# A change to a kernel

A Trainium2 kernel in Tile for eight cores. Each change is traced through the code before it is run; then its result is given, and at the end why.

## The reference

~~~python
import numpy as np
import jax
import jax.numpy as jnp
def _softmax(x, axis=-1):
    return jax.nn.softmax(x, axis=axis)
def _gelu(x):
    return jax.nn.gelu(x, approximate=True)
def _silu(x):
    return jax.nn.silu(x)
def _sigmoid(x):
    return jax.nn.sigmoid(x)
def _layernorm(x, axis=-1, eps=1e-05):
    m = jnp.mean(x, axis=axis, keepdims=True)
    v = jnp.var(x, axis=axis, keepdims=True)
    return (x - m) / jnp.sqrt(v + eps)
def _scatter_add(tgt, idx, src, axis=0):
    return tgt.at[idx].add(src)
def _segment_sum(src, seg, n):
    return jax.ops.segment_sum(src, seg, n)
kernel_name = 'mk_sandwich_d1_jaxref_r2_cc0a2e'
def setup_float32(seed: int=0):
    np.random.seed(seed)
    _w = jnp.asarray
    def _L0_attn_setup():
        import jax, jax.numpy as jnp
        import numpy as np
        B, S, D = (8, 1024, 512)
        key = jax.random.key(0)
        x = jax.random.normal(key, (B, S, D), dtype=jnp.float32)
        return {'x': x}
    _L0_attn_in = _L0_attn_setup()
    def _L0_ffn_setup():
        import jax, jax.numpy as jnp
        import numpy as np
        NUM_EXPERTS = 8
        TOP_K = 2
        D_MODEL = 512
        EXPERT_CAP = 256
        B, S = (4, 1024)
        key = jax.random.key(0)
        ks = jax.random.split(key, 4)
        scale = 1.0 / np.sqrt(D_MODEL)
        x = jax.random.normal(ks[0], (B, S, D_MODEL), dtype=jnp.float32)
        gate_w = jax.random.normal(ks[1], (D_MODEL, NUM_EXPERTS), dtype=jnp.float32) * scale
        w1 = jax.random.normal(ks[2], (NUM_EXPERTS, D_MODEL, EXPERT_CAP), dtype=jnp.float32) * scale
        b1 = jnp.zeros((NUM_EXPERTS, EXPERT_CAP), dtype=jnp.float32)
        w2 = jax.random.normal(ks[3], (NUM_EXPERTS, EXPERT_CAP, D_MODEL), dtype=jnp.float32) * (1.0 / np.sqrt(EXPERT_CAP))
        b2 = jnp.zeros((NUM_EXPERTS, D_MODEL), dtype=jnp.float32)
        return {'x': x, 'gate_w': gate_w, 'w1': w1, 'b1': b1, 'w2': w2, 'b2': b2}
    _L0_ffn_in = _L0_ffn_setup()
    _d = {'L0_attn_x': _L0_attn_in['x'], 'L0_ffn_gate_w': _L0_ffn_in['gate_w'], 'L0_ffn_w1': _L0_ffn_in['w1'], 'L0_ffn_b1': _L0_ffn_in['b1'], 'L0_ffn_w2': _L0_ffn_in['w2'], 'L0_ffn_b2': _L0_ffn_in['b2']}
    _x0 = _d['L0_attn_x']
    _d['L0_attn_x'] = jax.random.normal(jax.random.fold_in(jax.random.key(0), 1), (8, 1024, 512), dtype=_x0.dtype)
    del _x0
    return _d
def reference_float32(L0_attn_x, L0_ffn_gate_w, L0_ffn_w1, L0_ffn_b1, L0_ffn_w2, L0_ffn_b2):
    def _L0_attn_ref(x):
        import jax, jax.numpy as jnp
        import numpy as np
        B, S, D = (8, 1024, 512)
        scores = jnp.einsum('bid,bjd->bij', x, x)
        attn = jax.nn.softmax(scores, axis=1)
        context = jnp.einsum('bij,bjd->bid', attn, x)
        return context
    def _L0_ffn_ref(x, gate_w, w1, b1, w2, b2):
        import jax, jax.numpy as jnp
        import numpy as np
        NUM_EXPERTS = 8
        TOP_K = 2
        D_MODEL = 512
        EXPERT_CAP = 256
        B, S = (4, 1024)
        Bx, Sx, D = x.shape
        xt = x.reshape(-1, D)
        gates = jax.nn.softmax(xt @ gate_w, axis=-1)
        topk_g, topk_i = jax.lax.top_k(gates, TOP_K)
        tok_w = topk_g.sum(axis=-1)
        sel = (topk_i[:, :, None] == jnp.arange(NUM_EXPERTS)[None, None, :]).any(axis=1)
        h = jax.nn.gelu(jnp.einsum('nd,edh->enh', xt, w1) + b1[:, None, :], approximate=False)
        y = jnp.einsum('enh,ehd->end', h, w2) + b2[:, None, :]
        out = jnp.einsum('end,ne,n->nd', y, sel.astype(x.dtype), tok_w)
        return out.reshape(Bx, Sx, D)
    x = L0_attn_x
    x = x + _layernorm(_L0_attn_ref(_layernorm(x, axis=-1)), axis=-1)
    x = x + _layernorm(_L0_ffn_ref(_layernorm(x, axis=-1), L0_ffn_gate_w, L0_ffn_w1, L0_ffn_b1, L0_ffn_w2, L0_ffn_b2), axis=-1)
    return x
_drawn_inputs = setup_float32
def setup_float32(seed=0):
    import zlib
    import numpy as np
    out = dict(_drawn_inputs(seed))
    spreads = {'L0_ffn_b1': (0.0, 0.1), 'L0_ffn_b2': (0.0, 0.1)}
    factors = {}
    for name, (base, spread) in spreads.items():
        noise = np.random.default_rng([zlib.crc32(name.encode()), seed]).standard_normal(out[name].shape)
        drawn = base * np.exp(spread * noise) if base else spread * noise
        out[name] = jnp.asarray(drawn.astype(out[name].dtype))
    for name, factor in factors.items():
        out[name] = (out[name] * factor).astype(out[name].dtype)
    return out
def setup_inputs():
    return {k: jnp.asarray(v).astype(jnp.bfloat16) for k, v in setup_float32(0).items()}
def reference(**inputs):
    out = reference_float32(**{k: v.astype(jnp.float32) for k, v in inputs.items()})
    return jax.tree.map(lambda v: v.astype(jnp.bfloat16), out)
~~~

## The kernel

This version passes the check below.

~~~python
import contextlib
import concourse.bass as bass
from concourse import mybir
from concourse.libnrt import (
    PhysicalAddress,
    get_dma_mask_from_physical,
    logical_to_physical_core_id,
)
from concourse.masks import make_identity
ACT = mybir.ActivationFunctionType
ALU = mybir.AluOpType
AX = mybir.AxisListType
ET = mybir.EngineType
BF = mybir.dt.bfloat16
F32 = mybir.dt.float32
I32 = mybir.dt.int32
U32 = mybir.dt.uint32
EPS = 1e-5
NE = 8
D = 512
NT = 8
def input_shard_spec():
    return {"L0_attn_x": (("core_a", "core_b", "hbm"), None, None)}
def kernel(tc, ins, outs):
    nc = tc.nc
    x, gw = ins["L0_attn_x"], ins["L0_ffn_gate_w"]
    w1, b1, w2, b2 = ins["L0_ffn_w1"], ins["L0_ffn_b1"], ins["L0_ffn_w2"], ins["L0_ffn_b2"]
    out = outs[0]
    V, A, G, T, S = nc.vector, nc.scalar, nc.gpsimd, nc.tensor, nc.sync
    groups = [[0, 1], [2, 3, 4], [5, 6, 7]]
    onchip = (0, 2)
    group_of = {i: n for n, g in enumerate(groups) for i in g}
    with (
        tc.tile_pool(name="const", bufs=1) as cp,
        tc.tile_pool(name="big", bufs=1) as bp,
        tc.tile_pool(name="work", bufs=3) as wp,
        tc.tile_pool(name="small", bufs=4) as sp,
        tc.tile_pool(name="dram", bufs=1, space=bass.MemoryType.DRAM) as dp,
        tc.psum_pool(name="ps1", bufs=1) as ps1,
        contextlib.ExitStack() as pools,
    ):
        recv = bp.tile([128, 7, NT, D], BF, name="recv")
        xs = bp.tile([128, NT, D], BF, name="xs")
        gws = cp.tile([128, 4, NE], BF, name="gws")
        b1s = cp.tile([128, NE, 2], BF, name="b1s")
        w1s = bp.tile([128, NE * 1024], BF, name="w1s")
        w2s = bp.tile([128, NE * 1024], BF, name="w2s")
        b2B = bp.tile([128, NE * D], BF, name="b2B")
        xg = [dp.tile([NE * 128, D], BF, name=f"xg{g}") for g in range(len(groups))]
        yg = [dp.tile([NE * 128, D], BF, name=f"yg{g}") for g in range(len(groups))]
        zt = cp.tile([128, D], BF, name="zt")
        G.memset(zt[:], 0.0)
        for t in range(NT):
            S.dma_start(out=xs[:, t, :], in_=x[0, t * 128:(t + 1) * 128, :])
        with nc.allow_non_contiguous_dma("small weights"):
            S.dma_start(out=gws[:], in_=gw.rearrange("(k p) e -> p k e", p=128))
            S.dma_start(out=b1s[:], in_=b1.rearrange("e (c p) -> p e c", p=128))
        x1 = bp.tile([128, NT, D], F32, name="x1")
        xT = x1[:, 0:4].rearrange("p a b -> p (a b)").bitcast(BF).rearrange("p (k t) -> p k t", k=4)
        for h in range(2):
            S.dma_start_transpose(out=xT[:, :, h * 512:(h + 1) * 512], in_=x[0, h * 512:(h + 1) * 512, :])
        def zero(g):
            S.dma_start(out=xg[g][0:1024, :].rearrange("(p r) d -> p r d", p=128),
                        in_=zt[:].unsqueeze(1).to_broadcast([128, 8, D]))
        for g in range(3):
            zero(g)
        for e in range(NE):
            S.dma_start(out=w1s[:, e * 1024:(e + 1) * 1024].rearrange("p (k h) -> p k h", k=4),
                        in_=w1[e].rearrange("(k p) h -> p k h", p=128))
        for e in range(NE):
            S.dma_start(out=w2s[:, e * 1024:(e + 1) * 1024].rearrange("p (c d) -> p c d", c=2),
                        in_=w2[e].rearrange("(c p) d -> p c d", p=128))
        S.dma_start(out=b2B[:], in_=b2[:, :].flatten().partition_broadcast(128))
        A.preload_act_table_set("natural_log_exp_and_others")
        eps = cp.tile([128, 1], F32, name="eps")
        G.memset(eps[:], EPS)
        ident = cp.tile([128, 128], BF, name="ident")
        make_identity(nc, ident[:])
        neg_half = cp.tile([128, 8], F32, name="neg_half")
        G.memset(neg_half[:], -0.5)
        ones_b = cp.tile([128, 128], BF, name="ones_b")
        G.memset(ones_b[:], 1.0)
        xnT = bp.tile([128, 4, 1024], BF, name="xnT")
        P = bp.tile([128, NT, 1024], BF, name="P")
        vhi = bp.tile([128, NT, D], BF, name="vhi")
        xth = xnT[:].rearrange("p k (a b) -> p (k a) b", a=2)
        ob = vhi
        mv0 = cp.tile([128, NT, 2], F32, name="mv0")
        r0 = cp.tile([128, NT], F32, name="r0")
        nb0 = cp.tile([128, NT], F32, name="nb0")
        xG = cp.tile([128, NT, NE], F32, name="xG")
        vG = cp.tile([128, NT, 2, NE], BF, name="vG")
        banks = [ps1.tile([128, 512], F32, name=f"bank{i}") for i in range(2)]
        turns = {"t": 0, "m": 0, "s": 0, "c": 0}
        def tp_turn(bank=None):
            turns["t"] += 1
            b = bank if bank is not None else turns["t"] % 2
            o = turns["t"] // 2 % 2 * 256 if bank is None else 0
            v = banks[b][:, o:o + 256]
            return v.bitcast(BF).rearrange("p (k c) -> p k c", k=4)
        def h_turn():
            turns["m"] += 1
            o = turns["m"] // 2 % 2 * 256
            return banks[turns["m"] % 2][:, o:o + 256].rearrange("p (a b) -> p a b", b=128)
        def m_turn(n, w, bank=None):
            if bank is not None:
                turns["c"] += 1
                o = 256 + turns["c"] % 8 * 32
                return banks[bank][:, o:o + n * w].rearrange("p (a b) -> p a b", b=w)
            turns["s"] += 1
            o = turns["s"] // 2 % 8 * 64
            return banks[turns["s"] % 2][:, o:o + n * w].rearrange("p (a b) -> p a b", b=w)
        def stats(mv, src):
            st = sp.tile([128, 6], F32, name="st")
            V.bn_stats(st[:], src)
            V.bn_aggr(mv, st[:])
        def norm_pair(t0):
            p2 = slice(t0, t0 + 2)
            V.scalar_tensor_tensor(nb0[:, p2], mv0[:, p2, 0], -1.0, r0[:, p2], ALU.mult, ALU.mult)
            for t in (t0, t0 + 1):
                xn = wp.tile([128, D], BF, name="xn")
                if t % 2 == 0:
                    V.tensor_scalar(xn[:], xs[:, t, :], mv0[:, t, 0:1], r0[:, t:t + 1], ALU.subtract, ALU.mult)
                else:
                    A.activation(xn[:], xs[:, t, :], ACT.Identity, bias=nb0[:, t:t + 1], scale=r0[:, t:t + 1])
                tp = tp_turn()
                for k in range(4):
                    T.transpose(tp[:, k, :], xn[:, k * 128:(k + 1) * 128], ident[:])
                A.copy(xnT[:, :, t * 128:(t + 1) * 128], tp)
        with tc.manual_schedule(engines={ET.DVE}):
            for t0 in range(0, NT, 2):
                for t in (t0, t0 + 1):
                    stats(mv0[:, t, :], xs[:, t, :])
                ve = sp.tile([128, 2], F32, name="ve")
                G.tensor_scalar(ve[:], mv0[:, t0:t0 + 2, 1], EPS, None, ALU.add)
                G.tensor_tensor(r0[:, t0:t0 + 2], ve[:], neg_half[:, 0:2], ALU.pow)
                if t0 >= 2:
                    norm_pair(t0 - 2)
            norm_pair(NT - 2)
        upper = cp.tile([128, 128], BF, name="upper")
        G.affine_select(upper[:], ones_b[:], pattern=[[1, 128]], compare_op=ALU.is_gt, fill=0.0,
                        base=0, channel_multiplier=-1)
        iota8 = cp.tile([128, NE], F32, name="iota8")
        G.iota(iota8[:], pattern=[[1, NE]], base=0, channel_multiplier=0,
               allow_small_or_imprecise_dtypes=True)
        row = cp.tile([128, 1], F32, name="row")
        G.iota(row[:], pattern=[[1, 1]], base=-128, channel_multiplier=1, allow_small_or_imprecise_dtypes=True)
        b1f = cp.tile([128, NE * 2], F32, name="b1f")
        G.tensor_copy(b1f[:], b1s[:].rearrange("p e c -> p (e c)"))
        gmp = m_turn(1, NE)[:, 0]
        for k in range(4):
            T.matmul(gmp, lhsT=ones_b[:], rhs=gws[:, k, :], start=(k == 0), stop=(k == 3))
        gm = cp.tile([128, NE], F32, name="gm")
        V.tensor_scalar(gm[:], gmp, 1.0 / D, None, ALU.mult)
        gc = cp.tile([128, 4, NE], F32, name="gc")
        V.tensor_tensor(gc[:], gws[:], gm[:].unsqueeze(1).to_broadcast([128, 4, NE]), ALU.subtract)
        gcb = cp.tile([128, 4, 2, NE], BF, name="gcb")
        V.tensor_copy(gcb[:, :, 0, :], gc[:])
        V.tensor_tensor(gcb[:, :, 1, :], gc[:], gcb[:, :, 0, :], ALU.subtract)
        scores_pool = contextlib.ExitStack()
        ps2 = scores_pool.enter_context(tc.psum_pool(name="ps2", bufs=3))
        for j in range(NT):
            s = ps2.tile([128, 2, 512], F32, name="s")
            mh = sp.tile([128, 2], F32, name="mh")
            for h in range(2):
                for k in range(4):
                    T.matmul(s[:, h, :], lhsT=xnT[:, k, j * 128:(j + 1) * 128],
                             rhs=xnT[:, k, h * 512:(h + 1) * 512], start=(k == 0), stop=(k == 3))
                V.reduce_max(mh[:, h:h + 1], s[:, h, :], axis=AX.X, negate=True)
            nm = sp.tile([128, 1], F32, name="nm")
            V.tensor_tensor(nm[:], mh[:, 0:1], mh[:, 1:2], ALU.min)
            sm = sp.tile([128, 1], F32, name="sm")
            A.activation(P[:, j, :], s[:].rearrange("p a b -> p (a b)"), ACT.Exp, bias=nm[:], accum_out=sm[:])
            a = sp.tile([128, 1], F32, name="a")
            V.reciprocal(a[:], sm[:])
            V.tensor_mul(a[:], a[:], r0[:, j:j + 1])
            eng = G if j < 5 else V
            eng.tensor_scalar(vhi[:, j, :], xs[:, j, :], mv0[:, j, 0:1], a[:], ALU.subtract, ALU.mult)
            xgp = m_turn(2, NE)
            for k in range(4):
                T.matmul(xgp.rearrange("p a b -> p (a b)"), lhsT=xT[:, k, j * 128:(j + 1) * 128],
                         rhs=gcb[:, k].rearrange("p a b -> p (a b)"), start=(k == 0), stop=(k == 3))
            V.tensor_copy(xG[:, j, :], xgp[:, 0])
            V.tensor_tensor(xG[:, j, :], xG[:, j, :], xgp[:, 1], ALU.add)
            vg = sp.tile([128, NE], F32, name="vg")
            V.tensor_scalar(vg[:], xG[:, j, :], a[:], None, ALU.mult)
            V.tensor_copy(vG[:, j, 0, :], vg[:])
            V.tensor_tensor(vG[:, j, 1, :], vg[:], vG[:, j, 0, :], ALU.subtract)
        scores_pool.close()
        ps3 = pools.enter_context(tc.psum_pool(name="ps3", bufs=5))
        banks.append(pools.enter_context(tc.psum_pool(name="ps4", bufs=1)).tile([128, 512], F32, name="bank2"))
        nmx = cp.tile([128, NT], F32, name="nmx")
        V.tensor_scalar(nmx[:], mv0[:, :, 0], -1.0, None, ALU.mult)
        tws = cp.tile([128, NT], F32, name="tws")
        tw2 = cp.tile([128, NT], F32, name="tw2")
        xslot = cp.tile([128, NT, 2], U32, name="xslot")
        pos = cp.tile([128, NT, 2], F32, name="pos")
        idf = cp.tile([128, NT, 2], F32, name="idf")
        selb = cp.tile([128, NT, NE], BF, name="selb")
        val = cp.tile([128, NT, NE], BF, name="val")
        oh = cp.tile([128, NT, 2, NE], BF, name="oh")
        mxs = cp.tile([128, NT, 8], F32, name="mxs")
        r2s = cp.tile([128, NT], F32, name="r2s")
        ctx = {}
        def context_mm(i0, j_outer=False, midway=None):
            c = [ps3.tile([128, D], F32, name="c") for _ in range(2)]
            m = m_turn(2, 2 * NE)
            def gate(q):
                sl = slice((i0 + q) * 128, (i0 + q + 1) * 128)
                for j in range(NT):
                    T.matmul(m[:, q, :], lhsT=P[:, j, sl], rhs=vG[:, j].rearrange("p a b -> p (a b)"),
                             start=(j == 0), stop=(j == NT - 1))
            def main(q, j):
                sl = slice((i0 + q) * 128, (i0 + q + 1) * 128)
                T.matmul(c[q][:], lhsT=P[:, j, sl], rhs=vhi[:, j, :], start=(j == 0), stop=(j == NT - 1))
            if j_outer:
                for j in range(NT):
                    main(0, j)
                    main(1, j)
                gate(0)
                gate(1)
            else:
                for q in range(2):
                    for j in range(NT):
                        main(q, j)
                    gate(q)
                    if q == 0 and midway:
                        midway()
            ctx[i0] = [c, m, sp.tile([128, 3], F32, name="vc")[:], sp.tile([128, 2], F32, name="rc"),
                       sp.tile([128, 2], F32, name="ss"), sp.tile([128, 2], F32, name="nbc")]
        def context_v(i0, q):
            c, m, vc, r, ss, nb = ctx[i0]
            if q == 0:
                sq = wp.tile([128, D], BF, name="sq", bufs=2)
                A.activation(sq[:], c[q][:], ACT.Square, scale=D ** -0.5, accum_out=vc[:, 0:1])
            else:
                stats(vc[:, 1:3], c[q][:])
        def rsqrt(out, v, scale, pool):
            if pool:
                G.tensor_scalar(v, v, scale, EPS, ALU.mult, ALU.add)
                G.tensor_tensor(out, v, neg_half[:, 0:2], ALU.pow)
            else:
                A.activation(v, v, ACT.Ln, bias=eps[:], scale=scale)
                A.activation(out, v, ACT.Exp, scale=-0.5)
        def warm():
            wt = sp.tile([128, 1], F32, name="wt", bufs=1)
            A.activation(wt[:], neg_half[:, 0:1], ACT.Gelu)
        def context_r(i0):
            c, m, vc, r, ss, nb = ctx[i0]
            rsqrt(r[:], vc[:, 0:3:2], 1.0, i0 == 6)
            if i0 == 6:
                mS = sp.tile([128, 2, 2 * NE], F32, name="mS", bufs=1)
                A.copy(mS[:], m)
                ctx[i0][1] = mS
        def context_x(i0):
            c, m, vc, r, ss, nb = ctx[i0]
            for q in range(2):
                i = i0 + q
                V.scalar_tensor_tensor(x1[:, i, :], c[q][:], r[:, q:q + 1], xs[:, i, :], ALU.mult, ALU.add)
                sq = wp.tile([128, D], BF, name="sq", bufs=2)
                A.activation(sq[:], x1[:, i, :], ACT.Square, bias=nmx[:, i:i + 1], accum_out=ss[:, q:q + 1])
        def context_r2(i0):
            c, m, vc, r, ss, nb = ctx[i0]
            p2 = slice(i0, i0 + 2)
            r2 = r2s[:, p2]
            rsqrt(r2, ss[:], 1.0 / D, i0 >= 4)
            eng = G if i0 >= 4 else V
            eng.tensor_tensor(nb[:], nmx[:, p2], r2, ALU.mult)
        def context_n(i0):
            nb = ctx[i0][5]
            for q in range(2):
                A.activation(xth[:, i0 + q, :], x1[:, i0 + q, :], ACT.Identity, bias=nb[:, q:q + 1],
                             scale=r2s[:, i0 + q:i0 + q + 1])
        def context_g(i0):
            c, m, vc, r, ss, nb = ctx[i0]
            p2 = slice(i0, i0 + 2)
            lg = sp.tile([128, 2, NE], F32, name="lg")
            ix = sp.tile([128, 2, 8], U32, name="ix")
            for q in range(2):
                V.scalar_tensor_tensor(lg[:, q, :], m[:, q, 0:NE], r[:, q:q + 1], xG[:, i0 + q, :], ALU.mult, ALU.add)
            for q in range(2):
                V.scalar_tensor_tensor(lg[:, q, :], m[:, q, NE:], r[:, q:q + 1], lg[:, q, :], ALU.mult, ALU.add)
            for q in range(2):
                V.max(mxs[:, i0 + q, :], lg[:, q, :])
            for q in range(2):
                V.max_index(ix[:, q, :], mxs[:, i0 + q, :], lg[:, q, :])
            V.tensor_copy(idf[:, p2], ix[:, :, 0:2])
            o = oh[:, p2]
            V.tensor_tensor(o.rearrange("p a b e -> p (a b) e"), iota8[:].unsqueeze(1).to_broadcast([128, 4, NE]),
                            idf[:, p2].rearrange("p a b -> p (a b)").unsqueeze(2).to_broadcast([128, 4, NE]),
                            ALU.is_equal)
            V.tensor_tensor(selb[:, p2, :], o[:, :, 0, :], o[:, :, 1, :], ALU.add)
        pres = {}
        def count_before(tiles):
            pre = m_turn(len(tiles), NE, 2)
            for q, i in enumerate(tiles):
                g = groups[group_of[i]]
                T.matmul(pre[:, q, :], lhsT=upper[:], rhs=selb[:, i, :], start=True, stop=(i == g[0]))
                for u in g[:g.index(i)]:
                    T.matmul(pre[:, q, :], lhsT=ones_b[:], rhs=selb[:, u, :], start=False, stop=(u == i - 1))
            pres[tiles[0]] = pre
        def slots(tiles):
            n, i0, pre = len(tiles), tiles[0], pres.pop(tiles[0])
            pt = slice(i0, i0 + n)
            V.scalar_tensor_tensor(val[:, pt], selb[:, pt], -128.0, pre, ALU.mult, ALU.add)
            pr = sp.tile([128, 2, 2, NE], F32, name="pr")
            for k in range(2):
                V.scalar_tensor_tensor(pr[:, 0:n, k, :], pre, 127.0, oh[:, pt, k, :], ALU.min, ALU.mult)
            V.reduce_sum(pos[:, pt].rearrange("p a b -> p (a b)"),
                         pr[:, 0:n].rearrange("p a b e -> p (a b) e"), axis=AX.X)
            V.scalar_tensor_tensor(xslot[:, pt], idf[:, pt], 128.0, pos[:, pt], ALU.mult, ALU.add)
        scat = [[] for _ in groups]
        def scatter(i):
            gi = group_of[i]
            for k in range(2):
                ins_ = G.indirect_dma_start(
                    out=xg[gi][:, :], out_offset=bass.IndirectOffsetOnAxis(ap=xslot[:, i, k:k + 1], axis=0),
                    in_=xth[:, i, :], in_offset=None)
                for prev in scat[gi]:
                    tc.declare_no_dep(ins_.ins, prev.ins, reason="scatters write disjoint rows")
                scat[gi].append(ins_)
        dmx = cp.tile([128, NT, 8], F32, name="dmx")
        es = cp.tile([128, NT, 8], F32, name="es")
        def gate_probs(t0, t1):
            n = t1 - t0
            d = dmx[:, t0:t1]
            V.tensor_tensor(d, mxs[:, t0:t1], mxs[:, t0:t1, 0:1].to_broadcast([128, n, 8]), ALU.subtract)
            V.tensor_tensor(d, d, r2s[:, t0:t1].unsqueeze(2).to_broadcast([128, n, 8]), ALU.mult)
            A.activation(d, d, ACT.Tanh, scale=0.5)
            e = es[:, t0:t1]
            V.tensor_scalar(e, d, -1.0, 1.0, ALU.mult, ALU.add)
            V.reciprocal(e, e)
            V.scalar_tensor_tensor(e, d, 1.0, e, ALU.add, ALU.mult)
        def token_weights(t0, t1):
            se = sp.tile([128, NT], F32, name="se", bufs=1)
            V.reduce_sum(se[:, t0:t1], es[:, t0:t1], axis=AX.X)
            V.reciprocal(se[:, t0:t1], se[:, t0:t1])
            V.tensor_add(tws[:, t0:t1], es[:, t0:t1, 0], es[:, t0:t1, 1])
            V.tensor_mul(tws[:, t0:t1], tws[:, t0:t1], se[:, t0:t1])
            V.tensor_mul(tw2[:, t0:t1], tws[:, t0:t1], tws[:, t0:t1])
        state = {}
        xbs = {}
        yall = bp.tile([128, NE, D], BF, name="yall")
        ys = [yall, xs, yall]
        Pt = P[:].rearrange("p a b -> p (a b)")
        Q = 4
        xs0 = bp.tile([128, 2 * Q * D], BF, name="xs0")
        xst = [xs0[:], Pt[:, 0:2 * Q * D], Pt[:, 2 * Q * D:4 * Q * D]]
        def fetch(gi, h):
            xb = xst[gi][:, h * Q * D:(h + 1) * Q * D].rearrange("p (k t) -> p k t", k=4)
            S.dma_start_transpose(out=xb, in_=xg[gi][h * 512:(h + 1) * 512, :])
            for q in range(Q):
                xbs[gi, h * Q + q] = xb[:, :, q * 128:(q + 1) * 128]
        def stage_h(gi, b):
            xb = xbs.pop((gi, b))
            h = h_turn()
            for c2 in range(2):
                for k in range(4):
                    o = b * 1024 + k * 256 + c2 * 128
                    T.matmul(h[:, c2, :], lhsT=w1s[:, o:o + 128], rhs=xb[:, k, :], start=(k == 0), stop=(k == 3))
            hT = wp.tile([128, 2, 128], BF, name="hT")
            for c2 in range(2):
                A.activation(hT[:, c2, :], h[:, c2, :], ACT.Gelu, bias=b1f[:, b * 2 + c2:b * 2 + c2 + 1])
            state[gi, b] = hT
        def stage_y(gi, b):
            hT = state.pop((gi, b))
            y = ps3.tile([128, D], F32, name="c")
            ysb = ys[gi][:, b, :]
            for c2 in range(2):
                o = b * 1024 + c2 * 512
                T.matmul(y[:], lhsT=hT[:, c2, :], rhs=w2s[:, o:o + 512], start=(c2 == 0), stop=(c2 == 1))
            V.tensor_tensor(ysb, y[:], b2B[:, b * 512:(b + 1) * 512], ALU.add)
        def store(gi, h):
            S.dma_start(out=yg[gi][h * 512:(h + 1) * 512, :].rearrange("(q p) d -> p q d", p=128),
                        in_=ys[gi][:, h * 4:h * 4 + 4, :])
        selT = {}
        def select(i):
            bs = wp.tile([128, NE, 128], BF, name="bs", bufs=2)
            for h in range(2):
                bc = ps3.tile([128, 4, 128], F32, name="c")
                for e in range(4):
                    T.matmul(bc[:, e, :], lhsT=val[:, i, h * 4 + e:h * 4 + e + 1].to_broadcast([128, 128]),
                             rhs=ident[:], start=True, stop=True)
                A.copy(bs[:, h * 4:h * 4 + 4, :], bc[:])
            st = wp.tile([128, NE, 128], BF, name="selT")
            V.tensor_scalar(st[:], bs[:], row[:], None, ALU.is_equal)
            selT[i] = st
        def combine_pe(i):
            st = selT.pop(i)
            f = ps3.tile([128, D], F32, name="c")
            for e in range(NE):
                T.matmul(f[:], lhsT=st[:, e, :], rhs=yall[:, e, :], start=(e == 0), stop=(e == NE - 1))
            finish_a(i, f)
        fin = {}
        def finish_a(i, f):
            mv = sp.tile([128, 2], F32, name="mvf")
            stats(mv[:], f[:])
            q = sp.tile([128, 1], F32, name="q")
            V.tensor_scalar(q[:], mv[:, 1:2], tw2[:, i:i + 1], EPS, ALU.mult, ALU.add)
            rr = sp.tile([128, 1], F32, name="rr")
            G.tensor_tensor(rr[:], q[:], neg_half[:, 0:1], ALU.pow)
            G.tensor_tensor(rr[:], rr[:], tws[:, i:i + 1], ALU.mult)
            fin[i] = f, mv, rr
        def finish_g(i):
            f, mv, rr = fin[i]
            cc = sp.tile([128, 1], F32, name="cc")
            V.scalar_tensor_tensor(cc[:], mv[:, 0:1], -1.0, rr[:], ALU.mult, ALU.mult)
            g = wp.tile([128, D], F32, name="g", bufs=2)
            A.activation(g[:], f[:], ACT.Identity, bias=cc[:], scale=rr[:])
            fin[i] = g
        def finish_o(i):
            V.tensor_tensor(ob[:, i, :], fin.pop(i)[:], x1[:, i, :], ALU.add)
        gathered = {}
        def gather(i):
            gi = group_of[i]
            ys = []
            for k in range(2):
                yk = wp.tile([128, D], BF, name=f"y{k}")
                G.indirect_dma_start(
                    out=yk[:], out_offset=None, in_=yg[gi][:, :],
                    in_offset=bass.IndirectOffsetOnAxis(ap=xslot[:, i, k:k + 1], axis=0))
                ys.append(yk)
            gathered[i] = ys
        def combine(i):
            ys = gathered.pop(i)
            f = wp.tile([128, D], BF, name="f", bufs=2)
            V.tensor_add(f[:], ys[0][:], ys[1][:])
            finish_a(i, f)
        started = []
        def root_of(arm):
            rank = arm.logical % 8
            return rank, logical_to_physical_core_id(arm.logical - rank, arm.node_id_4, trn_type="TRN2")
        def enter():
            cc = stack.enter_context(
                tc.collective(replica_groups=[list(range(8))], shared_outs=[recv[:]], sems=NT))
            started.append(cc)
        def send(tiles):
            cc = started[0]
            for arm in tc.SwitchCoreId([ET.Pool], n=128):
                rank, root = root_of(arm)
                if rank == 0 and len(started) == 1:
                    cc.wait_entry_barrier(synchronizes=[recv[:]])
                elif rank:
                    pa = PhysicalAddress.from_phys(root, node_id=arm.node_id_4)
                    for t in tiles:
                        cc.remote_dma(recv[:, rank - 1, t, :], ob[:, t, :], remote_sem=cc.sems[t],
                                      pid=pa.pnc, routing_id=pa.rid,
                                      dma_engine_mask=get_dma_mask_from_physical(arm.pa.phys, root))
            started.append(1)
        def collect(tiles):
            cc = started[0]
            for arm in tc.SwitchCoreId([ET.Pool, ET.SP], n=128):
                rank, root = root_of(arm)
                if rank == 0:
                    inc = 0
                    for r in range(1, 8):
                        ph = logical_to_physical_core_id(arm.logical + r, arm.node_id_4, trn_type="TRN2")
                        inc += bin(get_dma_mask_from_physical(ph, root)).count("1")
                    for t in tiles:
                        S.dma_start(out=out[0, t * 128:(t + 1) * 128, :], in_=ob[:, t, :])
                        cc.wait_inc(cc.sems[t], inc, acquire=[recv[:, :, t, :]])
                        S.dma_start(
                            out=out[1:8, t * 128:(t + 1) * 128, :].rearrange("r p d -> p r d"),
                            in_=recv[:, :, t, :])
        items = [(g, b) for g in range(len(groups)) for b in range(NE)]
        N = len(items)
        def do(*calls):
            return [(lambda f=f, a=a: f(*a)) for f, *a in calls]
        hooks = {0: do((context_x, 6), (scatter, 4), (context_r2, 6), (scatter, 5), (fetch, 1, 0), (fetch, 1, 1), (context_g, 6)),
                 1: do((count_before, [6, 7]), (slots, [6, 7])),
                 2: do((context_n, 6), (scatter, 6), (scatter, 7)),
                 4: do((select, 0)),
                 5: do((select, 1), (fetch, 2, 0), (fetch, 2, 1)),
                 7: do((gate_probs, 0, 8), (token_weights, 0, 8)),
                 9: do((combine_pe, 0)),
                 10: do((combine_pe, 1)),
                 11: do((finish_g, 0)),
                 12: do((enter,), (finish_o, 0), (send, [0]), (finish_g, 1)),
                 13: do((finish_o, 1), (send, [1]), (store, 1, 0)),
                 17: do((store, 1, 1)),
                 18: do((gather, 2), (gather, 3), (gather, 4), (collect, [0]), (collect, [1])),
                 19: do((select, 5)),
                 20: do((select, 6)),
                 21: do((select, 7)),
                 N: do((combine, 2)),
                 N + 1: do((combine, 3), (finish_g, 2))}
        with contextlib.ExitStack() as stack:
            stack.enter_context(tc.manual_schedule(engines={ET.PE, ET.Pool, ET.SP, ET.DVE, ET.Activation}))
            context_mm(0, True)
            context_v(0, 0)
            context_v(0, 1)
            context_r(0)
            context_x(0)
            context_g(0)
            context_r2(0)
            context_mm(2)
            context_v(2, 0)
            context_n(0)
            context_v(2, 1)
            count_before([0, 1])
            slots([0, 1])
            scatter(0)
            scatter(1)
            fetch(0, 0)
            fetch(0, 1)
            context_r(2)
            context_x(2)
            context_g(2)
            context_r2(2)
            context_mm(4)
            context_v(4, 0)
            context_n(2)
            context_v(4, 1)
            count_before([2, 3])
            slots([2, 3])
            scatter(2)
            scatter(3)
            context_r(4)
            warm()
            context_x(4)
            context_g(4)
            context_mm(6)
            context_r2(4)
            context_v(6, 0)
            context_v(6, 1)
            context_r(6)
            context_n(4)
            count_before([4, 5])
            slots([4, 5])
            for n in range(N + 2):
                if n < N:
                    stage_h(*items[n])
                if 1 <= n <= N:
                    stage_y(*items[n - 1])
                for h in hooks.get(n, ()):
                    h()
            finish_o(2)
            send([2])
            finish_g(3)
            combine(4)
            finish_o(3)
            send([3])
            combine_pe(5)
            collect([2])
            finish_g(4)
            finish_o(4)
            send([4])
            combine_pe(6)
            finish_g(5)
            finish_o(5)
            send([5])
            combine_pe(7)
            finish_g(6)
            finish_o(6)
            send([6])
            finish_g(7)
            finish_o(7)
            send([7])
            for i in range(3, 8):
                collect([i])
~~~

## The check

Each version is built for the chip and then run in the instruction-level simulator with its race detector on. The run must end, and the outputs must be finite and agree with the reference within bounds. A version can fail by a data race, a semaphore race, a deadlock, NaN or inf, wrong values, a read of memory that it has not written, or a refusal by the build. The simulator fills memory that was never written with NaN and refuses most reads of bytes that still belong to an earlier tile. Tile gives a tile its slot at its first write; tiles of one tag take their slots in the order in which the code first writes them, while other ready work may be reordered; a deadlock over slots is found when the kernel is built. The race detector takes semaphore waits and drains, with what follows from them, as order. Queue order serves between TensorE's matmuls and transposes, except in the row-tile case below; on another engine it does not order a compute instruction's write after an earlier compute instruction's read, whatever the distance. It also counts as data races, when nothing orders them, two engines on one PSUM bank and 32-partition quadrant, reads included; two matmuls from different row tiles of one tiling mode into one bank and quadrant; and two Pool instructions in which different Q7 cores both read or both write the same 16 partitions, the cores being counted from each operand's start partition. A wait on an engine's compute instruction covers its earlier compute instructions. Most reads of SBUF or PSUM bytes last written under another tensor's name are refused, padding included.

## Change 1, to the kernel above

~~~diff
--- before.py
+++ after.py
@@ -192,7 +192,7 @@
         nmx = cp.tile([128, NT], F32, name="nmx")
         V.tensor_scalar(nmx[:], mv0[:, :, 0], -1.0, None, ALU.mult)
         tws = cp.tile([128, NT], F32, name="tws")
-        tw2 = cp.tile([128, NT], F32, name="tw2")
+        ew = cp.tile([128, NT], F32, name="ew")
         xslot = cp.tile([128, NT, 2], U32, name="xslot")
         pos = cp.tile([128, NT, 2], F32, name="pos")
         idf = cp.tile([128, NT, 2], F32, name="idf")
@@ -266,9 +266,9 @@
             rsqrt(r2, ss[:], 1.0 / D, i0 >= 4)
             eng = G if i0 >= 4 else V
             eng.tensor_tensor(nb[:], nmx[:, p2], r2, ALU.mult)
-        def context_n(i0):
+        def context_n(i0, qs=(0, 1)):
             nb = ctx[i0][5]
-            for q in range(2):
+            for q in qs:
                 A.activation(xth[:, i0 + q, :], x1[:, i0 + q, :], ACT.Identity, bias=nb[:, q:q + 1],
                              scale=r2s[:, i0 + q:i0 + q + 1])
         def context_g(i0):
@@ -334,10 +334,10 @@
         def token_weights(t0, t1):
             se = sp.tile([128, NT], F32, name="se", bufs=1)
             V.reduce_sum(se[:, t0:t1], es[:, t0:t1], axis=AX.X)
-            V.reciprocal(se[:, t0:t1], se[:, t0:t1])
             V.tensor_add(tws[:, t0:t1], es[:, t0:t1, 0], es[:, t0:t1, 1])
+            V.reciprocal(tws[:, t0:t1], tws[:, t0:t1])
             V.tensor_mul(tws[:, t0:t1], tws[:, t0:t1], se[:, t0:t1])
-            V.tensor_mul(tw2[:, t0:t1], tws[:, t0:t1], tws[:, t0:t1])
+            V.scalar_tensor_tensor(ew[:, t0:t1], tws[:, t0:t1], EPS, tws[:, t0:t1], ALU.mult, ALU.mult)
         state = {}
         xbs = {}
         yall = bp.tile([128, NE, D], BF, name="yall")
@@ -395,11 +395,9 @@
         def finish_a(i, f):
             mv = sp.tile([128, 2], F32, name="mvf")
             stats(mv[:], f[:])
-            q = sp.tile([128, 1], F32, name="q")
-            V.tensor_scalar(q[:], mv[:, 1:2], tw2[:, i:i + 1], EPS, ALU.mult, ALU.add)
             rr = sp.tile([128, 1], F32, name="rr")
-            G.tensor_tensor(rr[:], q[:], neg_half[:, 0:1], ALU.pow)
-            G.tensor_tensor(rr[:], rr[:], tws[:, i:i + 1], ALU.mult)
+            G.tensor_tensor(rr[:], mv[:, 1:2], ew[:, i:i + 1], ALU.add)
+            G.tensor_tensor(rr[:], rr[:], neg_half[:, 0:1], ALU.pow)
             fin[i] = f, mv, rr
         def finish_g(i):
             f, mv, rr = fin[i]
@@ -466,24 +464,25 @@
         N = len(items)
         def do(*calls):
             return [(lambda f=f, a=a: f(*a)) for f, *a in calls]
-        hooks = {0: do((context_x, 6), (scatter, 4), (context_r2, 6), (scatter, 5), (fetch, 1, 0), (fetch, 1, 1), (context_g, 6)),
-                 1: do((count_before, [6, 7]), (slots, [6, 7])),
-                 2: do((context_n, 6), (scatter, 6), (scatter, 7)),
+        hooks = {0: do((context_n, 4, (1,)), (scatter, 4), (context_x, 6), (context_r2, 6), (scatter, 5),
+                       (fetch, 1, 0), (fetch, 1, 1), (context_g, 6)),
+                 1: do((context_n, 6, (0,))),
+                 2: do((count_before, [6, 7]), (slots, [6, 7]), (context_n, 6, (1,)), (scatter, 6), (scatter, 7)),
                  4: do((select, 0)),
                  5: do((select, 1), (fetch, 2, 0), (fetch, 2, 1)),
                  7: do((gate_probs, 0, 8), (token_weights, 0, 8)),
-                 9: do((combine_pe, 0)),
-                 10: do((combine_pe, 1)),
-                 11: do((finish_g, 0)),
-                 12: do((enter,), (finish_o, 0), (send, [0]), (finish_g, 1)),
-                 13: do((finish_o, 1), (send, [1]), (store, 1, 0)),
-                 17: do((store, 1, 1)),
-                 18: do((gather, 2), (gather, 3), (gather, 4), (collect, [0]), (collect, [1])),
-                 19: do((select, 5)),
-                 20: do((select, 6)),
-                 21: do((select, 7)),
-                 N: do((combine, 2)),
-                 N + 1: do((combine, 3), (finish_g, 2))}
+                 13: do((store, 1, 0), (combine_pe, 0)),
+                 15: do((finish_g, 0)),
+                 16: do((enter,), (finish_o, 0), (send, [0])),
+                 17: do((store, 1, 1), (combine_pe, 1), (collect, [0])),
+                 18: do((gather, 2), (gather, 3), (gather, 4)),
+                 19: do((finish_g, 1),),
+                 20: do((finish_o, 1), (send, [1]), (collect, [1]), (select, 5)),
+                 21: do((select, 6)),
+                 22: do((select, 7)),
+                 23: do((combine, 2)),
+                 N: do((combine, 3), (finish_g, 2)),
+                 N + 1: do((finish_o, 2), (send, [2]), (combine, 4), (finish_g, 3))}
         with contextlib.ExitStack() as stack:
             stack.enter_context(tc.manual_schedule(engines={ET.PE, ET.Pool, ET.SP, ET.DVE, ET.Activation}))
             context_mm(0, True)
@@ -524,7 +523,7 @@
             context_v(6, 0)
             context_v(6, 1)
             context_r(6)
-            context_n(4)
+            context_n(4, (0,))
             count_before([4, 5])
             slots([4, 5])
             for n in range(N + 2):
@@ -534,10 +533,6 @@
                     stage_y(*items[n - 1])
                 for h in hooks.get(n, ()):
                     h()
-            finish_o(2)
-            send([2])
-            finish_g(3)
-            combine(4)
             finish_o(3)
             send([3])
             combine_pe(5)
~~~

### Trace

1. The diff, hunk by hunk.
 - `tw2` becomes `ew`, the same [128, 8] F32 in pool `const`.
 - `context_n` gains `qs`; it touches `xth`, `x1`, `nbc`, `r2s`.
 - `token_weights` now leaves se/(e0+e1) in `tws` and EPS·tws² in `ew`; `se` is no longer inverted.
 - `finish_a` loses tag `q` and one DVE instruction; Pool adds `mv[:, 1:2]` and `ew`, then takes the power.
 - Hooks 0 to 2 move `context_n(4)` q=1, `context_n(6)` and `count_before`/`slots` for tiles 6 and 7.
 - Hooks 9 to N+1 move `combine_pe(0)` from 9 to 13 and `combine_pe(1)` from 10 to 17; `finish_g`, `enter`, `send`, `collect`, `select(5..7)` and `combine(2..4)` move too. Touched, among others: `yall`, PSUM tag `c`, `selT`, `f`, `g`, `recv`, `cc.sems`.
 - The preamble calls `context_n(4, (0,))`; the tail drops `finish_o(2)`, `send([2])`, `finish_g(3)`, `combine(4)`, which reappear in hook N+1.

2. Algebra of the scale. Before: rr = w·(var·w² + EPS)^-0.5 with w = (e0+e1)/se. Now `tws` = se·1/(e0+e1) = 1/w, `ew` = EPS/w², and rr = (var + EPS/w²)^-0.5. Multiplying numerator and denominator by w shows them equal. Is any old meaning of `tws` still used? Only `token_weights` and the old `finish_a` read it. `V.reciprocal(tws...)` runs after the add that writes `tws`, and `se` is written by `reduce_sum` first. `ew` is written at hook 7, and its first read is at hook 13. The two Pool operands are F32 in SBUF, which Pool can reach. This closes.

3. Split of `context_n`. Tile 5 of `xth` is written at hook 0 by `(context_n, 4, (1,))`; its reader `(scatter, 5)` stands later in the same list. Tile 4 was written by `context_n(4, (0,))` before the loop, and `(scatter, 4)` follows. Tile 6 is written at n=1, tile 7 at n=2 before `(scatter, 6), (scatter, 7)`. `nbc` and `r2s` for pair 6 come from `context_r2(6)` at n=0. `slots([6, 7])` at n=2 fills `xslot` before those scatters, and `selb` came from `context_g(6)` at n=0. The transposes `(fetch, 2, ..)` remain at n=5, after the scatters of group 2. Closed.

4. The moved combines on `yall`. The aliasing line is `ys = [yall, xs, yall]`: groups 0 and 2 share `yall`. `items` is (0,0)..(0,7), (1,0)..(1,7), (2,0)..(2,7), so N=24 and item 16 is (2,0). The loop body at trip n issues `stage_h(*items[n])`, then `stage_y(*items[n - 1])`, then the hooks.
 - n=1: `stage_y(0,0)` writes `yall[:, 0, :]`.
 - n=8: `stage_y(0,7)` writes `yall[:, 7, :]`; group 0 is complete.
 - n=9..16: `stage_y(1,0..7)` writes `xs`.
 - n=13: hook `combine_pe(0)` reads `yall[:, 0..7, :]`, still all group 0. Right.
 - n=17: `stage_y(*items[16])` is `stage_y(2, 0)`, whose `ysb = ys[gi][:, b, :]` is `yall[:, 0, :]`.

5. Does `combine_pe(1)` come before that overwrite? It now sits in hook 17: `17: do((store, 1, 1), (combine_pe, 1), (collect, [0]))`. Hooks run after `stage_y` in the same trip. So the code first traces `V.tensor_tensor(ysb, y[:], b2B[...], ALU.add)` into `yall[:, 0, :]` with group 2's expert 0 rows. Only then come the matmuls `rhs=yall[:, e, :]` for e=0..7. Dependencies are tracked in traced order, so the e=0 matmul waits for the new write and reads it. There is no race: the read is ordered behind the wrong writer. Previously this combine was at hook 10, seven trips before the overwrite.

6. What does tile 1 receive? `group_of[1]` is 0 (`groups[0] = [0, 1]`), and `val[:, 1]` holds positions within group 0's rows. `selT[1][:, 0, :]` therefore picks rows of `yall[:, 0, :]` by group 0 slot numbers, while the bytes belong to tokens of tiles 5 to 7, or to the expert applied to zero rows. Experts 1 to 7 are still right, since `stage_y(2,1)` is at n=18. Each token of tile 1 that chose expert 0 sums one right and one foreign expert output. About two of eight experts are chosen per token, so around a quarter of the 128 rows on each core, roughly 32, are affected. The sum goes through a layernorm to unit scale before the residual, so the error per such row is of the order of the term itself, far above bf16 rounding. About 3% of all output rows carry it, and every value stays finite.

7. Does the reuse hide something that fails earlier? Group 2's write at n=17 is ordered after `combine_pe(0)`'s reads at n=13 by tracked dependencies. The bytes keep the name `yall` and were written, so no read is refused.

8. PSUM tag `c`, `bufs=5`. `combine_pe(0)` takes one slot at n=13 and frees it at `finish_g(0)`, n=15; between them `stage_y` at 14 and 15 take two. `combine_pe(1)` at 17 is freed at `finish_g(1)`, n=19, with two `stage_y` tiles between. `select(5)` at n=20 takes two after that release. No wait points forward.

9. Other tags. `selT` has 3 slots: tiles 0, 1, 5 fill them; tile 6 at n=21 needs tile 0's, released by the combine at 13; tile 7 needs tile 1's, released at 17. `f` has 2 slots: `combine(2)` at 23, `combine(3)` at 24; `combine(4)` at 25 needs `finish_g(2)`, issued at 24. `g` for tile 3 at 25 follows `finish_o(1)` at 20. `rr` and `mvf` have 4 slots each and few live at once. These close.

10. Collective. `enter` at 16 precedes `send([0])`. `collect([0])` at 17 stands on SP after `store(1, 1)`, so the gathers at 18 do not depend on an SP instruction behind it. Rank 0 waits for tile 0 sends that other ranks issue at n=16 without needing rank 0's later work. `send([1])` precedes `collect([1])` at 20. The transposing fetches end at n=5, well before `enter`. The relevant hazard, in the Trainium skill's page on debugging hangs (crossbar transposes in flight beside remote writes), does not arise in this order, since the Gelu chain of group 2 consumes those fetches from n=16 on, and the last `fetch` issues eleven trips before `enter`. No deadlock shows.

11. Forecast. The certain fault is step 5: `stage_y(2, 0)` at n=17 replaces `yall[:, 0, :]` before `combine_pe(1)` reads it, on every schedule. It is properly synchronised and written memory, so neither the race detector nor the memory checks should object. The expected failure is finite wrong rows in token tile 1 of every batch.

Verdict before the run: it gives wrong values (chance of passing: 3 in 100).

### Result

The version gave wrong values.

~~~text
AssertionError: relative error 7.020430e-02 > 2e-2
assert 0.07020430242002001 < 0.02
~~~

## Trying a fix

Step 5 found the fault. The message's 7.020430e-02, against the bound 2e-2, measures finite wrong rows in tile 1 on each core: hook 17 runs combine_pe(1) after stage_y(2, 0) has replaced yall[:, 0, :]. Its reads must be traced at hook 16.

~~~diff
--- before.py
+++ after.py
@@ -474,6 +474,6 @@
                  13: do((store, 1, 0), (combine_pe, 0)),
                  15: do((finish_g, 0)),
-                 16: do((enter,), (finish_o, 0), (send, [0])),
-                 17: do((store, 1, 1), (combine_pe, 1), (collect, [0])),
+                 16: do((enter,), (finish_o, 0), (send, [0]), (combine_pe, 1)),
+                 17: do((store, 1, 1), (collect, [0])),
                  18: do((gather, 2), (gather, 3), (gather, 4)),
                  19: do((finish_g, 1),),
~~~

At hook 16 yall still holds all eight group 0 blocks, so the write by stage_y(2, 0) now waits for the combine's reads. Tile 1's c tile lives from 16 to finish_g(1) at 19, leaving four of five slots for the one-at-a-time y tiles; selT is released sooner. Pool's two rr instructions follow send([0]) and, of the other engines, wait only for DVE. A second fault in the moved collective calls, hidden by the value error, is the remaining risk and looks small. Chance of passing: 93 in 100.

The patched version passed the check.

The pass confirms that tracing `combine_pe(1)` before `stage_y(2, 0)` cures the fault in the check; the patched version was not run on a chip. It gives up one trip of the combine's postponement, 16 in place of 17, and keeps the rest. "Its reads must be traced at hook 16" is too narrow: any hook from 8, where group 0 completes, to 16 precedes the overwrite. The transposes of step 10 were not tested alone.

## Why change 1 failed

A read is served by the last write traced before it, and the loop body traces `stage_y` before the hooks of its trip. Tracked dependencies then enforce that order, right or wrong. Before the change, `combine_pe(1)` in hook 10 stood seven trips ahead of group 2's first write into the shared buffer. A chip would compute the same wrong rows, since the program itself orders them so (not run).

The trace in hindsight. Steps 4 and 5 hold and decided it. Step 6's 32 rows assume even routing, an estimate. Step 10 rests partly on a guess: group 2's second fetch is first consumed at n=20, after `enter` at 16, so consumption does not show that transpose complete before the first send; neither result reports a fault there. The failing result settles that the build found no slot deadlock and that the fault surfaced as wrong values. The trace named no second fault, and the patched version showed none.

To carry over. When a read is moved later in a software pipeline whose groups share one output buffer, compute the trip in which the next group first writes it, and whether that write is traced before the hook in the same trip.
